# A change to a kernel

A Trainium2 kernel in raw Bass. Each change is traced through the code before it is run; then its result is given, and at the end why.

## The inputs

From the reference program:

~~~python
kernel_name = 'mk_macaron_d1_jaxref_r8_1e8380'
~~~

The reference program's inputs, by name, type and shape:

~~~text
L0_attn_x: float32 [32, 256, 128]
L0_attn_in_w1: float32 [512, 128]
L0_attn_conv_w1: float32 [256, 1, 4]
L0_attn_conv_b1: float32 [256]
L0_attn_xp_w1: float32 [40, 256]
L0_attn_dtp_w1: float32 [256, 8]
L0_attn_dtp_b1: float32 [256]
L0_attn_A_log1: float32 [256, 16]
L0_attn_Dvec1: float32 [256]
L0_attn_out_w1: float32 [128, 256]
L0_attn_in_w2: float32 [512, 128]
L0_attn_conv_w2: float32 [256, 1, 4]
L0_attn_conv_b2: float32 [256]
L0_attn_xp_w2: float32 [40, 256]
L0_attn_dtp_w2: float32 [256, 8]
L0_attn_dtp_b2: float32 [256]
L0_attn_A_log2: float32 [256, 16]
L0_attn_Dvec2: float32 [256]
L0_attn_out_w2: float32 [128, 256]
L0_ffn_gate_w: float32 [8, 128]
L0_ffn_wg: float32 [8, 512, 128]
L0_ffn_wu: float32 [8, 512, 128]
L0_ffn_wd: float32 [8, 128, 512]
~~~

## The kernel

This version passes the check below. Parts that the changes do not touch are left out, as marked.

~~~python
from contextlib import ExitStack
import concourse.bass as bass
from concourse import mybir
F32 = mybir.dt.float32
F32R = mybir.dt.float32r
I32 = mybir.dt.int32
U32 = mybir.dt.uint32
ALU = mybir.AluOpType
ACT = mybir.ActivationFunctionType
AX_X = mybir.AxisListType.X
P = 128
DMA = 16
# ... lines 13 to 62 left out
def macaron_kernel(nc, x, gateT, wgT, wuT, wdT, inT, xpT, dtpT, chan, outT, ident, tri, e_rank,
                   e_reset, tile_rank, dest, pad, out):
    T, D = x.shape
    L = 256
    NT = T // P
    NP = T // (2 * L)
    E = gateT.shape[1]
    I = wgT.shape[1] // E
    IC = I // P
    DI = inT.shape[2] // 2
    C = DI // P
# ... lines 74 to 79 left out
    S = 2
    W = S * L
    G = 4
    NG = NT // G
    HT = 2
    TP = HT * P
    TILES = -(-(2 * T + E * (TP - 1)) // TP)
    TILES = -(-TILES // 4) * 4
    assert D == P and C == 2 and I == 512 and W == 512 and NG == NP and NG % 2 == 0
    CONV, CB, DTB, DSK, ALOG = 0, 4, 5, 6, 7
    xn_rows = nc.dram_tensor("token_rows", [T, D], F32, kind="Internal").ap()
    rows = nc.dram_tensor("state_rows", [2, 2 * NS, W], F32, kind="Internal").ap()
    yt = nc.dram_tensor("token_outputs", [2 * T + 4 * TP, D], F32, kind="Internal").ap()
    with ExitStack() as ctx:
# ... lines 94 to 97 left out
        X = sb("X", [P, NT, D])
# ... lines 99 to 109 left out
        id_sb = sb("id_sb", [P, P])
# ... lines 111 to 113 left out
        dest_sb = sb("dest_sb", [P, NT, 2])
# ... lines 115 to 118 left out
        assert 8 * C * W <= 2 * E * I
        unit = [wgu[:, k * C * W:(k + 1) * C * W] for k in range(8)]
        MV = sb("MV", [P, G, 2])
        shift = sb("shift", [P, G])
        xn4 = sb("xn4", [P, G, D])
# ... lines 124 to 139 left out
        CW = C * W
        BUF = R * (3 * CW + W) + 3 * CW
        buf = sb("buf", [P, BUF])
# ... lines 143 to 165 left out
        part_of = carve(10288, 2 * NT)
        col_of = carve(10416, 2 * NT)
        dest1 = carve(10544, 2 * NT)
# ... lines 169 to 189 left out
        Cs = carve(2 * R * CW, R * W).rearrange("p (b w) -> p b w", b=R)
        rest = R * (2 * CW + W)
        prod = carve(rest, 2 * CW).rearrange("p (b w) -> p b w", b=2)
        Bs = carve(rest + 2 * CW, 2 * W).rearrange("p (b w) -> p b w", b=2)
        tmp = over[:, R * CW:(R + 1) * CW]
        xnT = carve(rest + 3 * CW, 2 * W).rearrange("p (b s t) -> p b s t", b=2, s=S)
        gat = carve(rest + 4 * CW, CW)
# ... lines 197 to 199 left out
        BCs = [sb(f"BCs{r}", [ROWS, W], F32R) for r in (0, 1)]
        bc_out = sb("bc_out", [BC, W])
# ... lines 202 to 208 left out
        pairs = [ctx.enter_context(nc.psum_tensor(f"bank{2 * i}_{2 * i + 1}", [P, 1024], F32)) for i in range(4)]
        bank = [pairs[i // 2][:, (i % 2) * 512:(i % 2 + 1) * 512] for i in range(8)]
        B_bank = bank[2:4]
        def turned_bank(n, c):
            last = (vector_before(0, n) - 1) % 2
            return B_bank[last if c else 1 - last]
        def half_in(n, b):
            return 1 if b == (vector_before(0, n) - 1) % 2 else 0
        names = """
            fetch_turn rstd_turn out_turn aggr_turn loaded_x0 loaded_x1 loaded_x2 loaded_x3 loaded_s loaded_m
            loaded_w pad_in y_pre0 y_pre1 y_pre2 y_in0 y_in1 y_in2 y_in3 consts xn_stored0 xn_stored1 xn_stored2 xn_stored3 iota_done
            hot_pe hot_part is_col hot_pool hot_act ids_ready
            gate_spread shift_all_done xn_act lT_pe lT_act lback_pe stats_done dve_norm act_norm xt_pre vareps_done rstd_done xn_done xt_done xnT_done
            logit_done logits_act route_dve route_pe route_act xin0 xin1 xin2
            xin3 st0 st1 st2 st3 turned_pe xhi_act xlo_dve whi_act wlo_dve gate_pe up_pe
            silu_act hid_dve down_pe yo_act comb_done comb_first stored diff_done mask_done slots_done
            experts_done expA_done dtp_zeroed diag_ready taps_spread taps_ready parts_ready skip_ready gT_pe gT_done BT_pe BT_done duT_pe duT_done scaled_done turned0 turned1 gated du_done dve_pre
            act_pre pe_pre vareps_pre rstd_pre shift_pre res_done pe_post negA_done bcB_ready bc_copied bc_stored C_in0 C_in1 C_in2 C_in3 B_in0 B_in1 dA_ready
            dP_ready0 dP_ready1 mul_done pool_mul_done scan_done0 scan_done1 hC_ready y_done""".split()
        s = {n: sem(n) for n in names}
        block = ctx.enter_context(nc.Block())
        @block.sync
        def _(sp):
            for dst, src in [(id_sb[:, :], ident), (tri_sb[:, :], tri), (gate_sb[:, :], gateT),
                             (rank_sb[:, :], e_rank), (er_sb[:, :], e_reset), (tn_sb[:, :], tile_rank),
                             (dest_sb[:, :, :], dest)]:
# ... lines 235 to 246 stand in the diff
            sp.wait_ge(s["dtp_zeroed"], 1)
            for dst, src in [(in_sb[:, :, :], inT.rearrange("r p n -> p r n")),
                             (xp_sb[:, :, :, :], xpT.rearrange("r p c n -> p r c n")),
                             (dtp_sb[BC:BC + RK, :, :], dtpT.rearrange("r k n -> k r n")),
                             (dtp_sb[LOW + BC:, :, :], dtpT.rearrange("r k n -> k r n")),
                             (ch[:, :, :, :], chan.rearrange("r p c n -> p r c n")),
                             (out_sb[:, :, :, :], outT.rearrange("r p c n -> p r c n"))]:
                sp.dma_start(dst, src).then_inc(s["loaded_m"], DMA)
            for k in range(2 * C):
                sp.dma_start(dtp_sb[BC + RK:BC + RK + 1, k // C, (k % C) * P:(k % C + 1) * P],
                             chan[k // C, :, k % C, DTB:DTB + 1].rearrange("p n -> n p"),
                             allow_slow_non_contiguous=True).then_inc(s["loaded_m"], DMA)
            def outputs_there(m):
# ... lines 260 to 266 stand in the diff
                sp.dma_start(y_pre[:, g % Y_BUFS, :, :, :], y_rows(g)).then_inc(s[f"y_pre{g % Y_BUFS}"], DMA)
            for g in range(MIDDLE):
                load_early(g)
            def store_rows(u, r):
                sp.wait_ge(s["bc_copied"], u + 1)
                sp.dma_start(rows[r, :, :], bc_out[:, :]).then_inc(s["bc_stored"], DMA)
            def fetch_C(u, r, n):
                if n == 0:
                    sp.wait_ge(s["bc_stored"], (u + 1) * DMA)
                    sp.sem_inc(s["fetch_turn"], 1)
                wait(sp, s["hC_ready"], u * NS + n + 1 - R)
                sp.dma_start(Cs[:, n % R, :], rows[r, NS + n:NS + n + 1, :].broadcast_to([P, W])
                             ).then_inc(s[f"C_in{n % R}"], DMA)
            def fetch_B(u, r, n):
                turn = pool_before(u, n)
                if n == POOL_UNITS[0]:
                    sp.wait_ge(s["bc_stored"], (u + 1) * DMA)
                    sp.sem_inc(s["fetch_turn"], 1)
                wait(sp, s["pool_mul_done"], turn - 1)
                sp.dma_start(Bs[:, turn % 2, :], rows[r, n:n + 1, :].broadcast_to([P, W])
                             ).then_inc(s[f"B_in{turn % 2}"], DMA)
            def pair_rows(p, last):
                for r in range(2):
                    u = p * 2 + r
                    for n in range(NS):
                        if n + FETCH_C < NS:
                            fetch_C(u, r, n + FETCH_C)
# ... lines 294 to 301 left out
                            store_rows(u + 1, 1 - r)
                        if r == 1 and n == SP_AT["rows"] and MIDDLE + Y_BUFS + p < NG:
                            load_early(MIDDLE + Y_BUFS + p)
            store_rows(0, 0)
            for n in range(FETCH_C):
                fetch_C(0, 0, n)
            fetch_B(0, 0, POOL_UNITS[0])
            for g in range(MIDDLE, MIDDLE + Y_BUFS):
                load_early(g)
            pair_rows(0, False)
            for p in range(1, NP - 1):
                pair_rows(p, False)
            pair_rows(NP - 1, True)
            sp.wait_ge(s["gated"], 2 * NP)
            sp.dma_start(wg_sb, wgT).then_inc(s["loaded_w"], DMA)
            sp.dma_start(wu_sb, wuT).then_inc(s["loaded_w"], DMA)
            sp.wait_ge(s["scaled_done"], turned_before(2 * NP, 0))
            sp.wait_ge(s["comb_done"], NG)
            sp.dma_start(wd_sb[:, :, :], wdT).then_inc(s["loaded_w"], DMA)
            for g in range(NG):
                store_tokens(1, g)
            outputs_there(1)
            for g in range(NG + 3):
                if g < NG:
                    if g >= 4:
                        sp.wait_ge(s["comb_done"], NG + g - 3)
                    sp.dma_start(y_in[:, g % 4, :, :, :], y_rows(g)).then_inc(s[f"y_in{g % 4}"], DMA)
# ... lines 329 to 335 stand in the diff
        def _(pool):
            pool.memset(ones_sb[:, :], 1.0).then_inc(s["consts"], 1)
            pool.memset(half[:, :], -0.5).then_inc(s["consts"], 1)
            pool.memset(dtp_sb[:, :, :], 0.0).then_inc(s["dtp_zeroed"], 1)
            pool.dma_start(pad_sb[:, :], pad).then_inc(s["pad_in"], DMA)
            def moe(m):
                for j in range(4):
                    cols = slice(j * NT // 4, (j + 1) * NT // 4)
                    pool.wait_ge(s["vareps_done"], m * 4 + j + 1)
                    pool.tensor_tensor(rs[:, cols], ve[:, cols], half[:, cols], ALU.pow).then_inc(s["rstd_done"], 1)
                NBATCH = 2 * NT // NB
                for k in range(NBATCH):
                    pool.wait_ge(s["is_col"], m * NBATCH + k + 1)
                    wait(pool, s["hot_pe"], m * NBATCH + k - 1)
                    pool.tensor_tensor(hot_col[:, k % 2, 0:POOL_B, :], is_col[:, k % 2, 0:POOL_B, :],
                                       dest1[:, k * NB:k * NB + POOL_B].unsqueeze(2).broadcast_to([P, POOL_B, COLS]),
                                       ALU.mult).then_inc(s["hot_pool"], 1)
                def get_tokens(i):
                    wait(pool, s["turned_pe"], m * TILES + i - 3)
                    pool.sem_inc(s["out_turn"], 1)
                    for h in range(HT):
                        pool.indirect_dma_start(
                            out=xin[:, i % 4, h, :], out_offset=None, in_=xn_rows[:, :],
                            in_offset=bass.IndirectOffsetOnAxis(ap=slot_token[:, i * HT + h:i * HT + h + 1], axis=0)
                        ).then_inc(s[f"xin{i % 4}"], DMA)
                def put_outputs(i):
                    pool.wait_ge(s["yo_act"], m * TILES + i + 1)
                    pool.sem_inc(s["out_turn"], 1)
                    for h in range(HT):
                        pool.indirect_dma_start(
                            out=yt[:, :], out_offset=bass.IndirectOffsetOnAxis(
# ... lines 367 to 378 left out
            def rstd(p):
                pool.wait_ge(s["dve_norm"], done(DVE_NORM, "aggr", p))
                pool.sem_inc(s["rstd_turn"], 1)
                pool.tensor_scalar(ve[:, G:2 * G], MV[:, :, 0], -1.0, None, ALU.mult)
                pool.tensor_scalar(ve[:, 0:G], MV[:, :, 1], EPS, None, ALU.add).then_inc(s["vareps_pre"], 1)
# ... lines 384 to 386 left out
                pool.tensor_tensor(shift[:, :], ve[:, G:2 * G], rs[:, 0:G], ALU.mult).then_inc(s["shift_pre"], 1)
            def product(p, r, n):
# ... lines 389 to 397 left out
                pool.tensor_tensor(prod[:, k, :].rearrange("p (c w) -> p c w", c=C),
                                   du[r].rearrange("p (c w) -> p c w", c=C),
                                   Bs[:, k, :].unsqueeze(1).broadcast_to([P, C, W]),
                                   ALU.mult).then_inc(s["pool_mul_done"], 1)
            def times_C(p, r, n):
# ... lines 403 to 408 left out
                pool.tensor_tensor(hC[:, b, :].rearrange("p (c w) -> p c w", c=C),
                                   hs[:, b, :].rearrange("p (c w) -> p c w", c=C),
                                   Cs[:, b, :].unsqueeze(1).broadcast_to([P, C, W]),
                                   ALU.mult).then_inc(s["hC_ready"], 1)
# ... lines 413 to 422 left out
            def size_times_input(p, r):
                pool.wait_ge(s["dve_pre"], done(DVE_PRE, f"delta{r}", p))
                pool.tensor_tensor(du[r], delta[r], xc[r], ALU.mult).then_inc(s["du_done"], 1)
# ... lines 426 to 433 left out
        def _(dve):
            V = nc.vector
            seq = [0]
            def chain(ins, name="route_dve", count=0):
                if name == "route_dve":
                    seq[0] += 1
                    count = seq[0]
                ins.then_inc(s[name], 1)
                dve.wait_ge(s[name], count)
            dve.wait_ge(s["loaded_s"], 7 * DMA)
            dve.wait_ge(s["consts"], 2)
            V.tensor_copy(sel[0:LOW, :], id_sb[0:LOW, 0:BC])
            chain(V.tensor_copy(sel[LOW:ROWS, :], id_sb[LOW:ROWS, LOW:LOW + BC]))
            iota = bank[5][:, 0:COLS]
            def moe(m):
# ... lines 449 to 454 left out
                def stats(g):
                    for t in range(G):
                        ins = V.bn_stats(ST[:, bass.ds(g * G + t, 1), :], X[:, bass.ds(g * G + t, 1), :])
                    ins.then_inc(s["stats_done"], 1)
                def moments(j):
                    if m == 0:
                        dve.wait_ge(s[f"loaded_x{j}"], DMA)
# ... lines 462 to 465 left out
                    chain(V.tensor_tensor(mean[:, q], ST[:, q, 1], ST[:, q, 4], ALU.add))
                    chain(V.tensor_tensor(ve[:, q], ST[:, q, 1], ST[:, q, 4], ALU.subtract))
                    chain(V.tensor_scalar(mean[:, q], mean[:, q], 0.5, None, ALU.mult))
                    chain(V.scalar_tensor_tensor(out=ve[:, q], in0=ve[:, q], scalar=0.25, in1=ve[:, q],
                                                 op0=ALU.mult, op1=ALU.mult))
                    chain(V.tensor_tensor(SLf[:, 0, q], ST[:, q, 2], ST[:, q, 5], ALU.add))
                    chain(V.scalar_tensor_tensor(out=ve[:, q], in0=SLf[:, 0, q], scalar=1.0 / D, in1=ve[:, q],
                                                 op0=ALU.mult, op1=ALU.add))
                    V.tensor_scalar(ve[:, q], ve[:, q], EPS, None, ALU.add).then_inc(s["vareps_done"], 1)
                def normalise(g, rows):
                    for t in range(ACT_TILES, G):
                        ins = V.tensor_scalar(rows[:, t:t + 1, :], X[:, bass.ds(g * G + t, 1), :],
                                              mean[:, bass.ds(g * G + t, 1)], rs[:, bass.ds(g * G + t, 1)],
                                              ALU.subtract, ALU.mult)
                    return ins
                def normalise_for_logits(g):
                    wait(dve, s["xt_done"], m * NG + g - 3)
                    wait(dve, s[f"xn_stored{g % 4}"], (m * NG + g) // 4 * DMA)
                    normalise(g, rowsN[:, g % 4, :, :]).then_inc(s["xn_done"], 1)
                moments(0)
                for j in range(4):
                    if j < 3:
                        moments(j + 1)
                    if m == 1 and j == 0:
                        dve.wait_ge(s["res_done"], 2 * NP)
                    dve.wait_ge(s["rstd_done"], m * 4 + j + 1)
                    q = slice(j * NT // 4, (j + 1) * NT // 4)
                    V.scalar_tensor_tensor(out=shift_all[:, q], in0=mean[:, q], scalar=-1.0, in1=rs[:, q],
                                           op0=ALU.mult, op1=ALU.mult).then_inc(s["shift_all_done"], 1)
                    for g in range(j * NG // 4, (j + 1) * NG // 4):
                        normalise_for_logits(g)
                dve.wait_ge(s["iota_done"], m + 1)
                chain(V.tensor_copy(slot_token[:, :], iota))
                chain(V.tensor_scalar(slot_token[:, :], slot_token[:, :], 7, None, ALU.bitwise_and))
                chain(V.tensor_copy(pad_out, slot_token[:, :]))
# ... lines 501 to 507 stand in the diff
                    one = O12[:, k, :, :]
                    chain(V.tensor_reduce(best[:, k, :], LG[:, :, :], AX_X, ALU.max))
                    chain(V.tensor_tensor(one, LGe, best[:, k, :].unsqueeze(1).broadcast_to([P, E, NT]),
                                          ALU.is_equal))
                    chain(V.tensor_tensor(one, one, rank_sb[:, :].unsqueeze(2).broadcast_to([P, E, NT]), ALU.mult))
                    chain(V.tensor_reduce(I1[:, k, :], one.rearrange("p e t -> p t e"), AX_X, ALU.max))
                    chain(V.tensor_tensor(one, rank_sb[:, :].unsqueeze(2).broadcast_to([P, E, NT]),
                                          I1[:, k, :].unsqueeze(1).broadcast_to([P, E, NT]), ALU.is_equal))
                    if k == 0:
                        chain(V.scalar_tensor_tensor(out=LG[:, :, :], in0=one.rearrange("p e t -> p t e"),
                                                     scalar=-3e38, in1=LG[:, :, :], op0=ALU.mult, op1=ALU.add))
                chain(V.tensor_tensor(MK[:, :, :], O12[:, 0, :, :], O12[:, 1, :, :], ALU.add), "mask_done", m + 1)
                chain(V.tensor_tensor(SLf[:, 0, :], best[:, 1, :], best[:, 0, :], ALU.subtract), "diff_done", m + 1)
                dve.wait_ge(s["route_act"], m + 1)
                chain(V.tensor_scalar(SLf[:, 0, :], SLf[:, 1, :], 1.0, None, ALU.add))
                chain(V.reciprocal(SLf[:, 0, :], SLf[:, 0, :]))
                chain(V.tensor_scalar(wt[:, 0, :], SLf[:, 0, :], 0.5, None, ALU.mult))
                chain(V.tensor_tensor(wt[:, 1, :], wt[:, 0, :], SLf[:, 1, :], ALU.mult))
                dve.wait_ge(s["route_pe"], 2 * m + 2)
                tot = bank[7][:, 0:E * NT]
                chain(V.tensor_tensor_scan(CS[:, :], er_sb[:, :], tot, 0.0, ALU.mult, ALU.add))
                CS3 = CS[:, :].rearrange("p (e t) -> p e t", e=E)
                chain(V.tensor_scalar(cnti[:, 0, :], CS3[:, :, NT - 1], float(TP - 1), None, ALU.add))
                chain(V.tensor_scalar(cnti[:, 1, :], cnti[:, 0, :], TP.bit_length() - 1, None, ALU.logical_shift_right))
                chain(V.tensor_copy(cnt[:, 0, :], cnti[:, 1, :]))
                chain(V.tensor_tensor_scan(cnt[:, 1, :], ones_sb[:, 0:E], cnt[:, 0, :], 0.0, ALU.mult, ALU.add))
                chain(V.tensor_tensor(cnt[:, 2, :], cnt[:, 1, :], cnt[:, 0, :], ALU.subtract))
                chain(V.tensor_scalar(cnt[:, 3, :], cnt[:, 2, :], float(TP), None, ALU.mult))
                chain(V.tensor_tensor(CS[:, :], CS[:, :], tot, ALU.subtract))
                chain(V.tensor_tensor(CS[:, :], CS[:, :], bank[6][:, 0:E * NT], ALU.add))
                chain(V.tensor_tensor(CS3, CS3, cnt[:, 3, :].unsqueeze(2).broadcast_to([P, E, NT]), ALU.add))
                for k in range(2):
                    chain(V.tensor_tensor(O12[:, k, :, :], O12[:, k, :, :], CS3, ALU.mult))
                    chain(V.tensor_reduce(SLf[:, k, :], O12[:, k, :, :].rearrange("p e t -> p t e"), AX_X, ALU.add))
                chain(V.tensor_copy(SLi.rearrange("p (t k) -> p t k", k=2), SLf[:, :, :].rearrange("p k t -> p t k")))
                chain(V.tensor_scalar(SLp, SLi, P - 1, None, ALU.bitwise_and))
                chain(V.tensor_copy(part_of, SLp))
# ... lines 545 to 547 left out
                for k in range(NBATCH):
# ... lines 549 to 555 left out
                    V.tensor_tensor(hot_part[:, k % 2, :, :], iota[:, 0:P].unsqueeze(1).broadcast_to([P, NB, P]),
                                    part_of[:, js].unsqueeze(2).broadcast_to([P, NB, P]),
# ... lines 558 to 560 left out
                chain(V.tensor_reduce(tef[:, :], tc8[:, :, :], AX_X, ALU.add))
                chain(V.tensor_scalar(te[:, :], tef[:, :], float(E - 1), None, ALU.min), "experts_done", m + 1)
                slots = bank[4][:, 0:COLS]
                dve.wait_ge(s["hot_pe"], (m + 1) * NBATCH)
                V.tensor_scalar(slot_token[:, :], slots, 1.0, -1.0, ALU.max, ALU.add)
                chain(V.tensor_scalar(empty, slots, 0.5, None, ALU.is_lt))
                V.tensor_scalar(slot_token[:, :], slot_token[:, :], 1, None, ALU.logical_shift_right)
                chain(V.tensor_tensor(empty, empty, pad_out, ALU.mult))
                chain(V.scalar_tensor_tensor(out=slot_out[:, :], in0=slots, scalar=-1.0, in1=empty,
                                             op0=ALU.add, op1=ALU.add), "ids_ready", m + 1)
# ... lines 571 to 575 left out
                def expert_of(i):
                    return dve.value_load(te[0:1, bass.ds(i, 1)], min_val=0, max_val=E - 1)
                def low_w(i, q, e):
                    dve.wait_ge(s["whi_act"], m * TILES + i + 1)
                    wait(dve, s["up_pe"], 2 * (m * TILES + i) - 2)
                    for k, w in ((0, wg_sb), (1, wu_sb)):
                        V.tensor_tensor(w_lo[:, q % 2, k * I:(k + 1) * I], w[:, bass.ds(e * I, I)],
                                        w_hi[:, q % 2, k * I:(k + 1) * I].bitcast(F32), ALU.subtract)
                    wait(dve, s["down_pe"], m * TILES + i - 3)
                    V.tensor_copy(wd_e[:, q, :].rearrange("p (c d) -> p c d", d=D),
                                  wd_sb[:, bass.ds(e * IC, IC), :]).then_inc(s["wlo_dve"], 1)
                def hidden(i, b, h):
# ... lines 588 to 591 left out
                    V.tensor_tensor(hid[:, b, h * 2 * TP:(h + 1) * 2 * TP], sg[:, h, :], bank[2 + h][:, :],
                                    ALU.mult).then_inc(s["hid_dve"], 1)
# ... lines 594 to 611 left out
            def combine(m, g, rows):
                for k in range(2):
                    for t in range(G):
                        xt = X[:, bass.ds(g * G + t, 1), :].rearrange("p t d -> p (t d)")
                        ins = V.scalar_tensor_tensor(out=xt, in0=rows[:, t, k, :], scalar=wt[:, k, bass.ds(g * G + t, 1)],
                                                     in1=xt, op0=ALU.mult, op1=ALU.add)
# ... lines 618 to 625 left out
            for r in range(2):
                for c in range(C):
                    ins = V.tensor_tensor(tap_diag[:, r * C + c, :, :],
                                          id_sb[:, :].unsqueeze(1).broadcast_to([P, KW, P]),
                                          ch[:, r, c, CONV:CONV + KW].unsqueeze(2).broadcast_to([P, KW, P]), ALU.mult)
            ins.then_inc(s["diag_ready"], 1)
            dve.wait_ge(s["taps_spread"], 2 * C)
            for r in range(2):
                for c in range(C):
                    cols = slice(c * P, (c + 1) * P)
                    ins = V.tensor_tensor(tapW[:, r, :, cols], bank[r * C + c].rearrange("p (j d) -> p j d", j=KW),
                                          in_sb[:, r, cols].unsqueeze(1).broadcast_to([P, KW, P]), ALU.mult)
            ins.then_inc(s["taps_ready"], 1)
            dve.wait_ge(s["taps_ready"], 1)
            for r in range(2):
                for c in range(C):
                    ins = V.tensor_scalar(in_sb[:, r, c * P:(c + 1) * P], id_sb[:, :], ch[:, r, c, DSK:DSK + 1], None,
                                          ALU.mult)
            ins.then_inc(s["skip_ready"], 1)
            dve.wait_ge(s["expA_done"], 1)
            V.tensor_scalar(negA[:, :, :, :], negA[:, :, :, :], -1.0, None, ALU.mult).then_inc(s["negA_done"], 1)
# ... lines 647 to 652 left out
            def layernorm(p):
# ... lines 654 to 656 left out
                for t in range(G):
                    ins = V.bn_stats(st[:, t, :], X[:, bass.ds(p * G + t, 1), :])
# ... lines 659 to 668 left out
            def step_size(p, r):
                dve.wait_ge(s["act_pre"], done(ACT_PRE, f"ln{r}", p))
                V.scalar_tensor_tensor(out=delta[r], in0=pairs[3][:, :], scalar=0.0, in1=tmp, op0=ALU.max,
                                       op1=ALU.add).then_inc(s["dve_pre"], 1)
            def gate(u, r):
                dve.wait_ge(s["y_done"], (u + 1) * NS)
                wait(dve, s["pe_post"], 2 * u)
                for h in range(S):
                    ins = V.tensor_tensor(gat[:, h * W:(h + 1) * W], bank[4 + h], zs[r][:, h * W:(h + 1) * W], ALU.mult)
                ins.then_inc(s["gated"], 1)
            def product(p, r, n):
# ... lines 680 to 684 left out
                for c in range(C):
                    wait(dve, s[f"scan_done{c}"], N)
                    V.tensor_tensor(bank[c], du[r][:, c * W:(c + 1) * W], B_bank[vector_before(0, n) % 2], ALU.mult).then_inc(s["mul_done"], 1)
            def scan(p, r, n):
# ... lines 689 to 692 left out
                if on_pool(n):
                    turn = pool_before(u, n)
                    dve.wait_ge(s["pool_mul_done"], turn + 1)
                    for c in range(C):
                        dve.wait_ge(s[f"dP_ready{c}"], turn + 1)
                        for q in range(S):
                            w = slice(c * W + q * L, c * W + (q + 1) * L)
                            ins = V.tensor_tensor_scan(hs[:, b, w], bank[c][:, q * L:(q + 1) * L],
                                                       prod[:, turn % 2, w], 0.0, ALU.mult, ALU.add)
# ... lines 702 to 704 left out
                for c in range(C):
                    w = slice(c * W, (c + 1) * W)
# ... lines 707 to 712 left out
                    V.tensor_tensor_scan(hs[:, b, w], dA[:, b, c, :, :].rearrange("p s t -> p (s t)"),
                                         source, 0.0, ALU.mult, ALU.add).then_inc(s[f"scan_done{c}"], 1)
# ... lines 715 to 764 left out
        def _(act):
            A = nc.scalar
            def moe(m):
                def evacuate(g):
                    act.wait_ge(s["xt_done"], m * NG + g + 1)
                    wait(act, s["lT_pe"], m * NG + g - 1)
                    A.activation(xnTr[:, g % 2, :], bank[g % 2], ACT.Copy).then_inc(s["xnT_done"], 1)
                def normalise_rows(g):
# ... lines 773 to 775 left out
                    for t in range(ACT_TILES):
                        at = g * G + t
                        ins = A.activation(rowsN[:, g % 4, t, :], X[:, at, :], ACT.Identity,
                                           bias=shift_all[:, at:at + 1], scale=rs[:, at:at + 1])
                    ins.then_inc(s["xn_act"], 1)
                def copy_logitsT(q):
                    act.wait_ge(s["lT_pe"], (m * 4 + q + 1) * G)
                    wait(act, s["lback_pe"], m * 4 + q - 1)
                    A.activation(logitsT[:, q % 2, :], bank[4 + q % 2], ACT.Copy).then_inc(s["lT_act"], 1)
                def copy_logits(q):
                    act.wait_ge(s["lback_pe"], m * 4 + q + 1)
                    A.activation(LG[:, q * 4 * G:(q + 1) * 4 * G, :].rearrange("p (j t) e -> p j t e", j=4),
                                 bank[6].rearrange("p (t j e) -> p j t e", t=G, j=4)[:, :, :, 0:E],
                                 ACT.Copy).then_inc(s["logits_act"], 1)
# ... lines 790 to 807 left out
                A.activation(SLf[:, 1, :], SLf[:, 0, :], ACT.Exp).then_inc(s["route_act"], 1)
                NBATCH = 2 * NT // NB
                for k in range(NBATCH):
                    act.wait_ge(s["is_col"], m * NBATCH + k + 1)
                    wait(act, s["hot_pe"], m * NBATCH + k - 1)
                    for j in range(POOL_B, NB):
                        ins = A.activation(hot_col[:, k % 2, j, :], is_col[:, k % 2, j, :], ACT.Copy,
                                           scale=dest1[:, k * NB + j:k * NB + j + 1])
                    ins.then_inc(s["hot_act"], 1)
                act.wait_ge(s["experts_done"], m + 1)
                def high_x(i, b):
                    act.wait_ge(s["turned_pe"], m * TILES + i + 1)
                    wait(act, s["up_pe"], 2 * (m * TILES + i) - 2)
                    A.activation(x_hi[:, b, :], bank[6][:, 0:TP], ACT.Copy).then_inc(s["xhi_act"], 1)
                def expert_of(i):
                    return act.value_load(te[0:1, bass.ds(i, 1)], min_val=0, max_val=E - 1)
                def high_w(i, b, e):
                    wait(act, s["up_pe"], 2 * (m * TILES + i) - 2)
                    wait(act, s["wlo_dve"], m * TILES + i - 1)
                    for k, w in ((0, wg_sb), (1, wu_sb)):
                        ins = A.activation(w_hi[:, b, k * I:(k + 1) * I], w[:, bass.ds(e * I, I)], ACT.Copy)
                    ins.then_inc(s["whi_act"], 1)
                def silu(i, h):
# ... lines 831 to 833 left out
                    A.activation(sg[:, h, :], bank[h][:, :], ACT.Silu).then_inc(s["silu_act"], 1)
                def copy_out(i, q, k):
                    act.wait_ge(s["down_pe"], m * TILES + i + 1)
                    wait(act, s[f"st{q}"], (m * (TILES // 4) + k) * HT * DMA)
                    A.activation(yo[:, q, :, :], bank[7][:, 0:HT * D].rearrange("p (h d) -> p h d", h=HT),
                                 ACT.Copy).then_inc(s["yo_act"], 1)
# ... lines 840 to 844 left out
                            e = expert_of(i + 1)
                            high_x(i + 1, (q + 1) % 2)
                            high_w(i + 1, (q + 1) % 2, e)
                        silu(i, 0)
                        if not (isinstance(i, int) and i == 0):
                            copy_out(i - 1, (q - 1) % 4, k if q else k - 1)
                        silu(i, 1)
                act.wait_ge(s["loaded_w"], (3 + 3 * m) * DMA)
                high_x(0, 0)
                high_w(0, 0, expert_of(0))
                four(0)
                with act.Fori(1, TILES // 4 - 1) as k:
                    four(k)
                four(TILES // 4 - 1)
                copy_out(TILES - 1, 3, TILES // 4 - 1)
            moe(0)
            act.wait_ge(s["loaded_m"], 10 * DMA)
            A.activation(negA[:, :, :, :], ch[:, :, :, ALOG:ALOG + NS], ACT.Exp).then_inc(s["expA_done"], 1)
            act.wait_ge(s["negA_done"], 1)
            def step(ins):
                ins.then_inc(s["act_pre"], 1)
            def normalise(p):
                act.wait_ge(s["shift_pre"], p + 1)
                wait(act, s["xt_pre"], p)
                for t in range(G):
                    ins = A.activation(xn4[:, t, :], X[:, bass.ds(p * G + t, 1), :].rearrange("p t d -> p (t d)"),
# ... lines 871 to 879 stand in the diff
                src = bank[7].rearrange("p (s t) -> p s t", s=S)
                A.activation(xnT[:, 0, :, :], src, ACT.Copy).then_inc(s["act_norm"], 1)
                A.activation(xnT[:, 1, :, ::-1], src, ACT.Copy).then_inc(s["act_norm"], 1)
            def silus(p, r):
                for c in range(C):
                    act.wait_ge(s["pe_pre"], done(PE_PRE, f"conv{c}_{r}", p))
                    step(A.activation(xc[r][:, c * W:(c + 1) * W], bank[6 + c], ACT.Silu, bias=ch[:, r, c, CB:CB + 1]))
                if not isinstance(p, int) or 2 * p + r >= 2:
                    act.wait_ge(s["gated"], 2 * p + r - 1)
                for c in range(C):
                    act.wait_ge(s["pe_pre"], done(PE_PRE, f"z{c}_{r}", p))
                    step(A.activation(zs[r][:, c * W:(c + 1) * W], bank[6 + c], ACT.Silu))
                A.preload_act_table_set("natural_log_exp_and_others")
            def split_hi(p, r):
                act.wait_ge(s["pe_pre"], done(PE_PRE, f"xdbl{r}", p))
                step(A.activation(BCs[r][:, :], bank[6][0:ROWS, :], ACT.Identity, bias=id_sb[0:ROWS, BC + RK:BC + RK + 1]))
                wait(act, s["bc_stored"], (p * 2 + r) * DMA)
                A.activation(bc_out[:, :], bank[6][0:BC, :], ACT.Copy).then_inc(s["bc_copied"], 1)
            def softplus_parts(p, r):
                if r or p:
                    act.wait_ge(s["dve_pre"], done(DVE_PRE, f"delta{1 - r}", p - 1 + r))
                for c, bk in ((0, bank[6]), (1, bank[7])):
                    act.wait_ge(s["pe_pre"], done(PE_PRE, f"dt{c}_{r}", p))
                    step(A.activation(tmp[:, c * W:(c + 1) * W], bk[:, :], ACT.Abs))
            def log1pexp(p, r):
                act.wait_ge(s["act_pre"], done(ACT_PRE, f"abs1_{r}", p))
                step(A.activation(tmp, tmp, ACT.Exp, scale=-1.0))
                act.wait_ge(s["act_pre"], done(ACT_PRE, f"exp{r}", p))
                step(A.activation(tmp, tmp, ACT.Ln, bias=1.0))
            def residual(u, p):
                act.wait_ge(s["pe_post"], 2 * u + 2)
                A.activation(X[:, p * G:(p + 1) * G, :], bank[6].rearrange("p (t d) -> p t d", t=G),
                             ACT.Copy).then_inc(s["res_done"], 1)
            def decay(p, r, n):
# ... lines 914 to 917 left out
                for c in range(C):
                    ins = A.activation(dA[:, n % R, c, :, 1:],
                                       delta[r][:, c * W:(c + 1) * W].rearrange("p (s t) -> p s t", s=S)[:, :, 1:],
                                       ACT.Exp, scale=negA[:, r, c, n:n + 1])
                ins.then_inc(s["dA_ready"], 1)
            def decay_to_bank(p, r, n):
                u = p * 2 + r
                for c in range(C):
                    act.wait_ge(s[f"scan_done{c}"], u * NS + n - 1)
                    A.activation(bank[c], delta[r][:, c * W:(c + 1) * W], ACT.Exp,
                                 scale=negA[:, r, c, n:n + 1]).then_inc(s[f"dP_ready{c}"], 1)
            def columns_of_B(u):
                act.wait_ge(s["BT_pe"], u + 1)
                A.activation(BT[:, u % 2, :, :], bank[7][:, 0:G * NS].rearrange("p (q n) -> p q n", n=NS),
                             ACT.Copy).then_inc(s["BT_done"], 1)
            def copy_duT(u, k):
# ... lines 934 to 936 left out
                A.activation(duT[:, 2 * k:2 * k + 2, :], bank[7].rearrange("p (q d) -> p q d", q=2),
                             ACT.Copy).then_inc(s["duT_done"], 1)
            def scale_by_B(u, n):
# ... lines 940 to 942 left out
                for q in range(G):
                    ins = A.activation(scaled[:, turned_before(u, n) % 2, q, :], duT[:, q, :], ACT.Copy,
# ... lines 945 to 1009 left out
        def _(pe):
            M = nc.tensor
            pe.wait_ge(s["loaded_s"], 7 * DMA)
            pe.wait_ge(s["consts"], 2)
            def moe(m):
                def turn(g):
# ... lines 1016 to 1018 left out
                    for t in range(G):
                        ins = M.transpose(bank[g % 2][:, t * P:(t + 1) * P], rowsN[:, g % 4, t, :], id_sb[:, :])
                    ins.then_inc(s["xt_done"], 1)
                def logits(g):
# ... lines 1023 to 1026 left out
                    M.matmul(bank[4 + q % 2], gate_pad[:, j, :], xnTr[:, g % 2, :],
                             start=(j == 0), stop=(j == 3)).then_inc(s["lT_pe"], 1)
                def turn_logits(q):
                    pe.wait_ge(s["lT_act"], m * 4 + q + 1)
                    wait(pe, s["logits_act"], m * 4 + q)
                    for t in range(G):
                        ins = M.transpose(bank[6][:, t * P:(t + 1) * P], logitsT[:, q % 2, t * P:(t + 1) * P], id_sb[:, :])
# ... lines 1034 to 1044 left out
                M.matmul(bank[5][:, 0:P], ones_sb[:, :], tri_sb[:, :], start=True, stop=True)
                M.matmul(bank[5][:, P:COLS], ones_sb[:, :], tri_sb[:, 0:COLS - P], start=True, stop=False)
                M.matmul(bank[5][:, P:COLS], ones_sb[:, :], ones_sb[:, 0:COLS - P], start=False,
# ... lines 1048 to 1050 left out
                M.matmul(bank[6][:, 0:E * NT], tri_sb[:, :], flat, start=True, stop=True).then_inc(s["route_pe"], 1)
                M.matmul(bank[7][:, 0:E * NT], ones_sb[:, :], flat, start=True, stop=True).then_inc(s["route_pe"], 1)
                NBATCH = 2 * NT // NB
                for k in range(NBATCH):
# ... lines 1055 to 1057 left out
                    for j in range(NB):
                        ins = M.matmul(bank[4][:, 0:COLS], hot_part[:, k % 2, j, :], hot_col[:, k % 2, j, :],
# ... lines 1060 to 1063 left out
                def turn_slots(i, q, k):
                    pe.wait_ge(s[f"xin{q}"], (m * (TILES // 4) + k + 1) * HT * DMA)
                    wait(pe, s["xlo_dve"], m * TILES + i)
                    for h in range(HT):
                        ins = M.transpose(bank[6][:, h * P:(h + 1) * P], xin[:, q, h, 0:D], id_sb[:, :])
                    ins.then_inc(s["turned_pe"], 1)
                def product(bk, b, at):
                    for c in range(2):
                        cols = slice(at + c * P, at + (c + 1) * P)
                        for j, (w, xx) in enumerate(((w_hi, x_hi), (w_hi, x_lo), (w_lo, x_hi))):
                            ins = M.matmul(bk[:, c * TP:(c + 1) * TP], w[:, b, cols],
# ... lines 1075 to 1086 left out
                def down(i, b, q):
                    pe.wait_ge(s["hid_dve"], 2 * (m * TILES + i) + 2)
                    wait(pe, s["yo_act"], m * TILES + i)
                    for h in range(HT):
                        for c in range(IC):
                            ins = M.matmul(bank[7][:, h * D:(h + 1) * D],
                                           hid[:, b, c * TP + h * P:c * TP + (h + 1) * P],
                                           wd_e[:, q, c * D:(c + 1) * D], start=(c == 0), stop=(c == IC - 1))
                    ins.then_inc(s["down_pe"], 1)
                def four(k):
                    for q in range(4):
                        i = k * 4 + q
                        if not (isinstance(i, int) and i == TILES - 1):
                            turn_slots(i + 1, (q + 1) % 4, k + 1 if q == 3 else k)
                        gate(i, q % 2, 0)
                        up(i, q % 2, 0)
                        if not (isinstance(i, int) and i == 0):
                            down(i - 1, (q - 1) % 2, (q - 1) % 4)
                        gate(i, q % 2, 1)
                        up(i, q % 2, 1)
                turn_slots(0, 0, 0)
                four(0)
                with pe.Fori(1, TILES // 4 - 1) as k:
                    four(k)
                four(TILES // 4 - 1)
                down(TILES - 1, 1, 3)
            moe(0)
            pe.wait_ge(s["yo_act"], TILES)
            pe.wait_ge(s["loaded_m"], 10 * DMA)
            def turn_norm(p):
                pe.wait_ge(s["act_norm"], done(ACT_NORM, "xn", p))
# ... lines 1118 to 1124 stand in the diff
                    pe.wait_ge(s["act_norm"], done(ACT_NORM, "xnTrev", p))
                    if c == 1:
                        wait(pe, s["duT_done"], 2 * (2 * p + r))
                    else:
                        wait(pe, s["res_done"], 2 * p + r - 2)
                        if r == 1:
                            pe.wait_ge(s["dve_pre"], done(DVE_PRE, "delta0", p))
                        elif p:
                            pe.wait_ge(s["dve_pre"], done(DVE_PRE, "delta1", p - 1))
                acc = bank[6 + c].rearrange("p (s t) -> p s t", s=S)
                for j in range(j0, j0 + taps):
                    ins = M.matmul(acc[:, :, j:], tapW[:, r, KW - 1 - j, c * P:(c + 1) * P], xnT[:, r, :, 0:L - j],
                                   start=(j == 0), stop=(j == KW - 1), skip_group_check=True)
                if j0 + taps == KW:
                    ins.then_inc(s["pe_pre"], 1)
            def project_z(p, r):
                for h in range(S):
                    pe.wait_ge(s["act_pre"], done(ACT_PRE, f"xc{h}_{r}", p))
                    for k in range(2):
                        ins = M.matmul(bank[6 + h][:, k * DI:(k + 1) * DI], xnT[:, r, h, k * P:(k + 1) * P],
                                       in_sb[:, r, DI:2 * DI], start=True, stop=True)
                    ins.then_inc(s["pe_pre"], 1)
            def turn_gated(u, r):
                pe.wait_ge(s["gated"], u + 1)
                for h in range(S):
                    if u + 2 < 2 * NP:
                        pe.wait_ge(s["dve_pre"], done(DVE_PRE, f"delta{r}", (u + 2) // 2))
                    else:
# ... lines 1153 to 1160 stand in the diff
                pe.wait_ge(s["act_pre"], done(ACT_PRE, f"z0_{r}", p))
                for c in range(C):
                    ins = M.matmul(bank[6][0:ROWS, :], xp_sb[:, r, c, :], xc[r][:, c * W:(c + 1) * W],
                                   start=(c == 0), stop=(c == C - 1))
                ins.then_inc(s["pe_pre"], 1)
            def project_dt(p, r):
                pe.wait_ge(s["dve_pre"], done(DVE_PRE, f"lo{r}", p))
                pe.wait_ge(s["bc_copied"], p * 2 + r + 1)
                pe.wait_ge(s["act_pre"], done(ACT_PRE, f"z1_{r}", p))
                pe.wait_ge(s["BT_done"], p * 2 + r + 1)
                for c, bk in ((0, bank[6]), (1, bank[7])):
                    for k in range(2):
                        ins = M.matmul(bk[:, :], dtp_parts[k][:, r, c * P:(c + 1) * P], BCs[r][:, :],
                                       start=(k == 0), stop=(k == 1))
                    ins.then_inc(s["pe_pre"], 1)
            def project_out(u, r, half):
                pe.wait_ge(s["gT_done"], 2 * u + 2)
                wait(pe, s["res_done"], u)
                for t in (2 * half, 2 * half + 1):
                    for c in range(C):
                        M.matmul(bank[6][:, t * D:(t + 1) * D], gat[:, (t * C + c) * P:(t * C + c + 1) * P],
                                 out_sb[:, r, c, :], start=(c == 0), stop=False)
                    ins = M.matmul(bank[6][:, t * D:(t + 1) * D], id_sb[:, :], X[:, (u // 2) * G + t, :],
                                   start=False, stop=True)
                ins.then_inc(s["pe_post"], 1)
            def spread(p, r, n):
                turn = vector_before(p * 2 + r, n)
# ... lines 1188 to 1193 left out
                M.matmul(B_bank[vector_before(0, n) % 2], sel[:, n:n + 1].broadcast_to([ROWS, P]), BCs[r][:, :],
                         start=True, stop=True).then_inc(s["bcB_ready"], 1)
            def turn_B(u):
# ... lines 1197 to 1199 left out
                for q in range(G):
                    ins = M.transpose(bank[7][:, q * NS:(q + 1) * NS], bc_out[0:NS, q * P:(q + 1) * P], id_sb[0:NS, 0:NS])
                ins.then_inc(s["BT_pe"], 1)
            def turn_du(u, r, k):
                pe.wait_ge(s["du_done"], u + 1)
                wait(pe, s["gT_done"], 2 * (u - 2) + 2)
                if k:
                    pe.wait_ge(s["duT_done"], 2 * u + 1)
                for q in (2 * k, 2 * k + 1):
                    for c in range(C):
                        at = (q % 2) * C * P + c * P
                        ins = M.transpose(bank[7][:, at:at + P], du[r][:, c * W + q * P:c * W + (q + 1) * P], id_sb[:, :])
                ins.then_inc(s["duT_pe"], 1)
            def turn_back(p, r, n):
# ... lines 1214 to 1217 left out
                for c in range(C):
                    wait(pe, s["mul_done"], 2 * (vector_before(u, n) - 1 + c))
                    for q in range(G):
                        ins = M.transpose(turned_bank(n, c)[:, q * P:(q + 1) * P],
                                          scaled[:, turned_before(u, n) % 2, q, c * P:(c + 1) * P], id_sb[:, :])
                    ins.then_inc(s[f"turned{c}"], 1)
            def skip(p, r):
# ... lines 1225 to 1229 left out
                for q in range(G):
                    for c in range(C):
                        at = (q % 2) * DI + c * P
                        M.matmul(bank[4 + q // 2][:, at:at + P], xc[r][:, c * W + q * P:c * W + (q + 1) * P],
                                 in_sb[:, r, c * P:(c + 1) * P], start=(q % 2 == 0 and c == 0), stop=False,
                                 skip_group_check=True)
            def sum_states(p, r, n):
                N = p * 2 * NS + r * NS + n
                pe.wait_ge(s["hC_ready"], N + 1)
                for q in range(G):
                    for c in range(C):
                        at = (q % 2) * DI + c * P
                        ins = M.matmul(bank[4 + q // 2][:, at:at + P],
                                       hC[:, n % R, c * W + q * P:c * W + (q + 1) * P], id_sb[:, :], is_transpose=True,
# ... lines 1244 to 1301 left out
            for k in range(2 * C):
                M.matmul(bank[k], ones_sb[:, :], tap_diag[:, k, :, :].rearrange("p j d -> p (j d)"),
# ... lines 1304 to 1332 left out
def kernel(**inputs):
# ... lines 1334 to 1338 left out
    T, D = x.shape[0] * x.shape[1], x.shape[2]
    wg, wu, wd = a["ffn_wg"], a["ffn_wu"], a["ffn_wd"]
    E, I, _ = wg.shape
    NT, IC = T // P, I // P
    NS, RK = a["attn_A_log1"].shape[1], a["attn_dtp_w1"].shape[1]
    DI = a["attn_A_log1"].shape[0]
    C = DI // P
# ... lines 1346 to 1388 left out
~~~

## The check

Each version is built for the chip and then run in the instruction-level simulator with its race detector on. The run must end, and the outputs must be finite and agree with the reference within bounds. A version can fail by a data race, a semaphore race, a deadlock, NaN or inf, wrong values, a read of memory that it has not written, or a refusal by the build. The simulator fills memory that was never written with NaN and refuses most reads of bytes that still belong to an earlier tile. The race detector takes semaphore waits and drains, with what follows from them, as order. Queue order serves between TensorE's matmuls and transposes, except in the row-tile case below; on another engine it does not order a compute instruction's write after an earlier compute instruction's read, whatever the distance. It also counts as data races, when nothing orders them, two engines on one PSUM bank and 32-partition quadrant, reads included; two matmuls from different row tiles of one tiling mode into one bank and quadrant; and two Pool instructions in which different Q7 cores both read or both write the same 16 partitions, the cores being counted from each operand's start partition. A wait on an engine's compute instruction covers its earlier compute instructions. Most reads of SBUF or PSUM bytes last written under another tensor's name are refused, padding included.

## Change 1, to the kernel above

~~~diff
--- before.py
+++ after.py
@@ -235,12 +235,12 @@
                 sp.dma_start(dst, src).then_inc(s["loaded_s"], DMA)
             for j in range(4):
                 t0, t1 = j * NT // 4, (j + 1) * NT // 4
-                sp.dma_start(X[:, t0:t1, :], x[t0 * P:t1 * P, :].rearrange("(t p) d -> p t d", p=P)
-                             ).then_inc(s[f"loaded_x{j}"], DMA)
+                sp.dma_start(X[:, t0:t1, :].rearrange("p (g t) d -> p g t d", t=G),
+                             x[t0 * P:t1 * P, :].rearrange("(g p t) d -> p g t d", p=P, t=G)).then_inc(s[f"loaded_x{j}"], DMA)
             def store_tokens(m, g):
                 sp.wait_ge(s["xn_done"], m * NG + g + 1)
                 sp.wait_ge(s["xn_act"], m * NG + g + 1)
-                sp.dma_start(xn_rows[g * G * P:(g + 1) * G * P, :].rearrange("(t p) d -> p t d", p=P),
+                sp.dma_start(xn_rows[g * G * P:(g + 1) * G * P, :].rearrange("(p t) d -> p t d", t=G),
                              rowsN[:, g % 4, :, :]).then_inc(s[f"xn_stored{g % 4}"], DMA)
             for g in range(NG):
                 store_tokens(0, g)
@@ -260,7 +260,7 @@
                 for b in range(4):
                     sp.wait_ge(s[f"st{b}"], (m + 1) * TILES // 4 * HT * DMA)
             def y_rows(g):
-                return yt[bass.ds(g * (2 * G * P), 2 * G * P), :].rearrange("(t p k) d -> p t k d", p=P, k=2)
+                return yt[bass.ds(g * (2 * G * P), 2 * G * P), :].rearrange("(p t k) d -> p t k d", t=G, k=2)
             outputs_there(0)
             def load_early(g):
                 wait(sp, s["comb_done"], g - Y_BUFS + 1)
@@ -329,7 +329,7 @@
                 if g >= 3:
                     h = g - 3
                     sp.wait_ge(s["comb_done"], NG + h + 1)
-                    sp.dma_start(out[h * G * P:(h + 1) * G * P, :].rearrange("(t p) d -> p t d", p=P),
+                    sp.dma_start(out[h * G * P:(h + 1) * G * P, :].rearrange("(p t) d -> p t d", t=G),
                                  X[:, h * G:(h + 1) * G, :]).then_inc(s["stored"], DMA)
             sp.wait_ge(s["stored"], NG * DMA)
         @block.gpsimd
@@ -501,7 +501,11 @@
                 dve.wait_ge(s["pad_in"], DMA)
                 chain(V.tensor_scalar(pad_out, pad_out, float(P), pad_sb[:, 0:1], ALU.mult, ALU.add))
                 chain(V.tensor_scalar(pad_out, pad_out, 1.0, None, ALU.add))
-                chain(V.tensor_scalar(dest1, dest_sb[:, :, :].rearrange("p t k -> p (t k)"), 1.0, None, ALU.add))
+                chain(V.tensor_scalar(part_of[:, 0:1], dest_sb[:, 0, 0:1], float(G - 1), None, ALU.mult))
+                for t in range(G):
+                    chain(V.tensor_scalar(dest1.rearrange("p (g t k) -> p g t k", t=G, k=2)[:, :, t, :],
+                                          dest_sb[:, :, :].rearrange("p (g t) k -> p g t k", t=G)[:, :, t, :],
+                                          part_of[:, 0:1], float(1 + 2 * t * (1 - P)), ALU.add, ALU.add))
                 dve.wait_ge(s["logits_act"], (m + 1) * 4)
                 LGe = LG[:, :, :].rearrange("p t e -> p e t")
                 for k in range(2):
@@ -871,9 +875,10 @@
                                        ACT.Identity, bias=shift[:, t:t + 1], scale=rs[:, t:t + 1])
                 ins.then_inc(s["act_norm"], 1)
             def copy_gated(u):
+                act.wait_ge(s["gT_pe"], 2 * u + 2)
                 for h in range(2):
-                    act.wait_ge(s["gT_pe"], 2 * u + h + 1)
-                    A.activation(gat[:, h * W:(h + 1) * W], bank[6 + h], ACT.Copy).then_inc(s["gT_done"], 1)
+                    A.activation(gat.rearrange("p (k h q) -> p k h q", k=G * C, h=2)[:, :, h, :],
+                                 bank[6 + h].rearrange("p (k q) -> p k q", k=G * C), ACT.Copy).then_inc(s["gT_done"], 1)
             def normT(p):
                 act.wait_ge(s["xt_pre"], p + 1)
                 wait(act, s["pe_pre"], done(PE_PRE, "z1_1", p - 1))
@@ -1118,7 +1123,7 @@
                 if not (isinstance(p, int) and p == 0):
                     pe.wait_ge(s["act_pre"], done(ACT_PRE, "z1_1", p - 1))
                 for t in range(G):
-                    ins = M.transpose(bank[7][:, t * P:(t + 1) * P], xn4[:, t, :], id_sb[:, :])
+                    ins = M.transpose(bank[7].rearrange("p (q t) -> p t q", t=G)[:, t, :], xn4[:, t, :], id_sb[:, :])
                 ins.then_inc(s["xt_pre"], 1)
             def convolve(p, r, c, j0, taps):
                 if j0 == 0:
@@ -1153,8 +1158,9 @@
                         pe.wait_ge(s["duT_done"], 2 * 2 * NP)
                         pe.wait_ge(s["gT_done"], 2 * u)
                         pe.wait_ge(s["res_done"], u)
+                    places = bank[6 + h].rearrange("p (t c k q) -> p c k q t", t=G, c=C, k=2)
                     for k in range(2 * C):
-                        ins = M.transpose(bank[6 + h][:, k * P:(k + 1) * P],
+                        ins = M.transpose(places[:, k % C, k // C, :, :],
                                           gat[:, h * W + k * P:h * W + (k + 1) * P], id_sb[:, :])
                     ins.then_inc(s["gT_pe"], 1)
             def project_x(p, r):
~~~

### Trace

1. The hunks, in order.
 - X load: `X[:, t0:t1, :]` and `x` are viewed as g, p, t; semaphores `loaded_x{j}`.
 - `store_tokens`: rows of `xn_rows` become (p t).
 - `y_rows`: rows of `yt` become (p t k).
 - Final store: rows of `out` become (p t).
 - `dest1`: one instruction becomes a scalar in `part_of[:, 0:1]` plus four strided ones, all chained on `route_dve`.
 - `copy_gated`: one wait for `2 * u + 2`, then two strided copies from banks 6 and 7 into `gat`.
 - `turn_norm`: transposes write bank 7 at a step of four.
 - `turn_gated`: transposes write banks 6 and 7 through `places`.

2. Sizes. `part_of` at 10288 and `col_of` at 10416 are 128 apart, and 128 = 2*NT, so NT = 64, T = 8192, NG = NP = 16. For j = 0 the load covers 16 tiles: g = 4, t = 4. Afterwards `X[p, 4g+t]` holds token 512g+4p+t. Both sides have shape [128, 4, 4, D], and t and d are adjacent on both sides. The last load, j = 3, covers tiles 48 to 63 and tokens 6144 to 8191, all in bounds. The partition is dim 0 on the SBUF side, which the Trainium skill's DMA page requires.

3. `store_tokens` writes row 512g+4p+t from `rowsN[p, g % 4, t]`, which was normalised from `X[p, 4g+t]`. DRAM therefore still holds token order. For g = 15 the last row is 7680+508+3 = 8191. The final store uses the same map, so `out` gets token order. The waits around both are unchanged.

4. Does the scatter reach the rows that `y_rows` reads? The old `y_rows` fixes the old dest as 1024g+256t+2p+k. The new one reads row 1024g+8p+2t+k. The difference is 6p+2t-256t. `part_of[:, 0:1]` = 2p*3 = 6p, and the immediate is 1+2t(1-128): 1, -253, -507, -761. For g=0, t=3, p=127, k=1 the old dest is 1023; 1023+762-761 = 1024, and the wanted value is 1016+6+1+1 = 1024. It matches. All values are small integers, exact in fp32. `slot_token` takes (value-1)>>1 = 512g+4p+t, the row written in step 3. The tables agree.

5. Is `part_of[:, 0:1]` safe to write there? It is written by `chain`, which waits on the instruction before the pointer scalar is read, so the stale scalar read that the Trainium skill describes for VectorE cannot occur. Each following instruction is chained. The later `V.tensor_copy(part_of, SLp)` follows those waits. In moe(1) the earlier readers include moe(0)'s `hot_part` instructions on the same engine, with many waits since. `part_of` lies in the same `prod` block as `dest1` (for R = 4, `rest` = 10240 and block 0 ends at 11264), so its hazard against the mixer is the one `dest1` already meets at this point. Some carves are left out, so an alias with another routing buffer cannot be excluded from the printed lines. The chain counter `seq[0]` grows in step with the increments, and no printed line on another engine waits for `route_dve`.

6. Shapes of the four: out is [128, 16, 2] with step 8, in is the same with the same step. One pointer scalar and one immediate is a legal pair; the `pad_out` line already mixes them. Every element of `dest1` is written over t = 0..3.

7. Routing only pairs `LG[p, tile]`, `wt[p, k, tile]` and `X[p, tile]`. The logits come from transposes of `rowsN`, tile by tile, so each row keeps its own logits. A different order among slots only permutes them. The combine reads `rows[:, t, k, :]` against `X[:, g*G+t]`, which matches step 4.

8. `turn_norm`: `xn4[:, t, :]` has partition q for token 4q+t. The output column is 4q+t: t=0 fills 0, 4, ..., 508 and t=3 fills 3, ..., 511. Bank 7 therefore holds token order for `(s t)` with 256 tokens a sequence, as `xnT` expects. The elements are fp32, so the two-at-a-time rule for narrow transposes in the Trainium skill's PSUM page does not apply. Nothing accumulates between the four, so clearing bits does no harm.

9. `turn_gated`: `gat[:, h*W+k*P:...]` holds channel half c = k%2 of stream tile 2h+k//2, since `sum_states` writes `bank[4+q//2]` at (q%2)*256+c*128. In `places`, q = 512/16 = 32, and the output [128, 32, 4] takes element i = 4q+t to column 128t+64c+32(k//2)+q. For k=3, i=127 that is 384+64+32+31 = 511. The four transposes fill 512 different columns of one bank. The moving identity has 128 columns and the output has 32*4 = 128, so counts agree; whether the builder wants equal ranks is not shown.

10. `copy_gated`: source block k' = 2t+c, 64 wide, goes to column 128k'+64h+q64. So `gat[:, (t*C+c)*P + q']` has q' = 64h+32kk+q, and token 4q'+t = 256h+128kk+4q+t, exactly the stream position transposed. `project_out` gives partition q', tile t, adds `X[q', 4p+t]`, and `residual` writes it back. Direction r=1 was not turned back before either, on printed lines, and the same positions are added.

11. Does the h=0 copy overwrite `gat` columns that the h=1 transposes still read? It now touches columns 512 and up, but the wait for `gT_pe` at 2u+2 covers both halves: 2 at u=0, 34 at u=16, 64 at u=31. It also covers bank reads against PE writes.

12. Does that wait close a cycle? The h=1 transposes repeat the waits of h=0: `dve_pre`, or `duT_done`, `gT_done` 2u and `res_done` u. None asks for 2u+1. `project_out` waits for 2u+2 after both transposes. `gate(u+1)` waits for `pe_post` 2u+2, so the next `gat` write stays ordered. No cycle appears.

13. All maps close in numbers and every overlap has a wait. The riskiest access is the h=0 copy across all of `gat`, closed by `act.wait_ge(s["gT_pe"], 2 * u + 2)`. What remains is the builder's view of a three-dimensional transpose output, and the left-out carves near `part_of`. The forecast is that the check is passed.

Verdict before the run: it passes the check (chance of passing: 83 in 100).

### Result

The version passed the check.

## Why change 1 passed

A near version failed with a data race:

~~~text
RaceCondition: Single-core race (core 0)
WRITE(buf) without proper synchronization with prior op READ(buf) which is PE instruction #3107, but this WRITE is only synchronized with PE instructions through #3106.
Prior Instruction I-21356 :  PE Matmult wait:S[dve_pre]>=6 out=[dt.float32@bank6_7_set+512:[[1024, 128], [1, 32], [128, 4]]] in=[dt.float32@id_sb_set:[[128, 128], [1, 128]], dt.float32@buf_set+14848:[[17408, 128], [1, 128]]] start_tensor_calc=True stop_tensor_calc=True is_transpose=True tile_size=(128, 128) tile_position=(0, 0) 
[cut]
~~~

From that version to this one:

~~~diff
--- before.py
+++ after.py
@@ -876,6 +876,6 @@
                 ins.then_inc(s["act_norm"], 1)
             def copy_gated(u):
+                act.wait_ge(s["gT_pe"], 2 * u + 2)
                 for h in range(2):
-                    act.wait_ge(s["gT_pe"], 2 * u + h + 1)
                     A.activation(gat.rearrange("p (k h q) -> p k h q", k=G * C, h=2)[:, :, h, :],
                                  bank[6 + h].rearrange("p (k q) -> p k q", k=G * C), ACT.Copy).then_inc(s["gT_done"], 1)
~~~

The easiest place to break is the in-place use of `gat`. `turn_gated` transposes it into banks 6 and 7, and `copy_gated` writes it back. The new view `"p (k h q) -> p k h q"` spreads each copy over all eight 128-column blocks. The h = 0 copy therefore also writes columns 512 and up, which the h = 1 transposes read.

The line that keeps this right is `act.wait_ge(s["gT_pe"], 2 * u + 2)`, placed before the loop.

The near version waited for `2 * u + h + 1`, so its first copy waited only for the h = 0 transposes. The message names the read: a PE transpose into `bank6_7_set+512`, which is bank 7, from `buf_set+14848`. With R = 4, `gat` starts at 10240 + 4096 = 14336, so 14848 is its column 512: the transpose with h = 1, k = 0. The write was ordered only through #3106, and the reader is #3107. The message is cut before the writer, which is likely the h = 0 copy, since the wait is all that differs.

The rule comes from the check: a write on one engine needs a wait that covers the earlier read on another. The stronger wait closes no cycle, because the h = 1 transposes need `gT_done` only up to `2 * u`.

The simulator pass settles nothing about a chip.

The trace in hindsight. Step 11 decided it: it saw that the h = 0 copy reaches columns 512 and up while the h = 1 transposes read there, and named the wait for 2u+2. Its values 2, 34 and 64 for u = 0, 16 and 31 recount correctly. Step 12 rightly found no cycle.



The doubt in steps 9 and 13 about a transpose output of three dimensions is settled for the build: the message prints that output as `[[1024, 128], [1, 32], [128, 4]]`, and this version passed. Step 5 left open whether `part_of` shares bytes with a buffer in left-out carves; the pass shows no race or wrong value from it. Step 4 inferred the old layout of `dest` from the old `y_rows`, its construction being left out, and the pass bears that out.

To carry over. When a copy back into a buffer changes from contiguous halves to a strided spread, list the columns each copy now writes, and check that the wait before the first copy covers every earlier read of them, including reads that belonged to the other half.
